# A change to a kernel

A Trainium2 kernel in Tile for eight cores. Each change is traced through the code before it is run; then its result is given, and at the end why.

## The inputs

From the reference program:

~~~python
kernel_name = 'mk_adaln_attn_ffn_d1_seqx_r8_3fd736'
~~~

The reference program's inputs, by name, type and shape, before any split over the cores:

~~~text
x: bfloat16 [4, 256, 256]
cond_2048: bfloat16 [4, 256]
L0_cond_W_ih: bfloat16 [256, 768]
L0_cond_W_hh: bfloat16 [256, 768]
L0_cond_b_ih: bfloat16 [768]
L0_cond_b_hh: bfloat16 [768]
L0_attn_Wq: bfloat16 [256, 2048]
L0_attn_bq: bfloat16 [2048]
L0_attn_Wk: bfloat16 [256, 2048]
L0_attn_bk: bfloat16 [2048]
L0_attn_Wv: bfloat16 [256, 2048]
L0_attn_bv: bfloat16 [2048]
L0_attn_Wo: bfloat16 [2048, 256]
L0_attn_bo: bfloat16 [256]
L0_cond2_W_emb: bfloat16 [256, 512]
L0_cond2_b_emb: bfloat16 [512]
L0_cond2_g_norm: bfloat16 [256]
L0_cond2_W_qkv: bfloat16 [256, 768]
L0_cond2_g_q: bfloat16 [16]
L0_cond2_g_k: bfloat16 [16]
L0_cond2_W_out: bfloat16 [256, 256]
L0_ffn_gate_w: bfloat16 [16, 256]
L0_ffn_expert_gate_up: bfloat16 [16, 352, 256]
L0_ffn_expert_down: bfloat16 [16, 256, 176]
L0_ffn_shared_gate_up: bfloat16 [1408, 256]
L0_ffn_shared_down: bfloat16 [256, 704]
L0_ffn_shared_gate_vec: bfloat16 [1, 256]
~~~

## The kernel

This version passes the check below. Parts that the changes do not touch are left out, as marked.

~~~python
from concourse import mybir
import concourse.bass as bass
import concourse.tile as tile
F32 = mybir.dt.float32
BF = mybir.dt.bfloat16
F16 = mybir.dt.float16
I32 = mybir.dt.int32
AF = mybir.ActivationFunctionType
OP = mybir.AluOpType
AX = mybir.AxisListType
ET = mybir.EngineType
BATCH = ("core_a", "core_b")
T = 256
# ... lines 14 to 18 left out
def kernel(tc, ins, outs):
    nc = tc.nc
    from contextlib import ExitStack
    with ExitStack() as top:
# ... lines 23 to 54 left out
        def load2(name, key, n, S=S):
# ... lines 56 to 126 left out
        mine1 = [S([128, 2, 128], BF, "mine1%d" % i) for i in range(2)]
# ... lines 128 to 137 left out
        cvec = S([128, 2], F32, "cvec")
# ... lines 139 to 142 left out
        wdT = S([128, 28, 256], BF, "wdT")
        rT = S([128, 2, 17], BF, "rT")
        esel = S([128, 28, 128], BF, "esel")
        def build_esel():
            es = esel[:].rearrange("p c r -> p (c r)")
            nc.gpsimd.memset(esel[:], 1.0)
# ... lines 149 to 162 left out
        def loadown(name, key):
            t = S([128, 8], BF, name)
            with nc.allow_non_contiguous_dma(reason="small"):
                nc.gpsimd.dma_start(out=t[:].unsqueeze(2), in_=ins[key].rearrange("(j s p) -> p j s", p=128, s=2)[:, :, bass.ds(par_g, 1)])
# ... lines 167 to 194 left out
        nc.gpsimd.tensor_copy(bof[:], boc[:])
        def late_consts():
            nc.vector.tensor_reduce(ptmp[:], ident[:].rearrange("p (h d) -> p h d", d=16), axis=AX.X, op=OP.max)
            for i in range(2):
                nc.vector.tensor_reduce(par32[:, i:i + 1], ptmp[:, i::2], axis=AX.X, op=OP.max)
            nc.vector.tensor_tensor(gg[:], gqc[:], gkc[:], op=OP.mult)
            nc.vector.tensor_scalar(bqf[:], bqf[:], ISQ, None, op0=OP.mult)
# ... lines 202 to 207 stand in the diff
            Z = pg.tile([128, 2, 256], F32, name="Z")
            N = [pg.tile([128, 128, 4], F32, name="N%d" % i) for i in range(2)]
            UD = pg.tile([128, 512], F32, name="UD")
            U = UD[:, 0:16].rearrange("p (s f) -> p s f", f=4)
            D1 = UD[:, 64:94].rearrange("p (s f) -> p s f", f=10)
            banks = [pg.tile([128, 512], F32, name="bk%d" % i)[:] for i in range(3)]
            nc.vector.memset(UD[:], 0.0)
            D1i = D1[:, 0, :].rearrange("p (c f) -> p c f", c=2)
            nc.vector.tensor_copy(D1i[:, :, 1:4:2], HB[:, 0, 4::5].unsqueeze(2).to_broadcast([128, 2, 2]))
            xtb = S([128, 2, 256], BF, "xtb")
            def setup_x():
                ptx = banks[0].bitcast(BF)[:, 0:512].rearrange("p (a t) -> p a t", t=128)
# ... lines 220 to 223 left out
                nc.vector.tensor_scalar(whh[:, :, 512:768], whh[:, :, 512:768], 0.5, None, op0=OP.mult)
                nc.gpsimd.tensor_copy(xT[:], xtb[:])
            def pre_rz(g, c, i):
# ... lines 227 to 229 left out
                for k in range(2):
                    nc.tensor.matmul(bank[:, c, ts_], wih[:, k, cs:cs + 128], xtb[:, k, ts_], start=(c == 0 and k == 0 and i == 0),
                                     stop=False, skip_group_check=True)
                pre_b(g, c, i)
            def pre_b(g, c, i):
                cs = g * 256 + c * 128
                nc.tensor.matmul((R, Z)[g][:, c, 128 * i:128 * i + 128], brow[:, cs:cs + 128], ones2[:, 0:128], start=False, stop=True,
                                 skip_group_check=True)
            def pre_1(g, c, i, k):
                cs = g * 256 + c * 128
                ts_ = slice(128 * i, 128 * i + 128)
                nc.tensor.matmul((R, Z)[g][:, c, ts_], wih[:, k, cs:cs + 128], xtb[:, k, ts_], start=False, stop=True, skip_group_check=True)
            def pre_n(i, c):
                cs = 512 + c * 128
                tb = slice(128 * i, 128 * i + 128)
                for k in range(2):
                    nc.tensor.matmul(N[i][:, :, 2 * c + 1], wih[:, k, cs:cs + 128], xtb[:, k, tb],
                                     start=(c == 0 and k == 0), stop=False, skip_group_check=True)
                for v in range(2):
                    nc.tensor.matmul(N[i][:, :, 2 * c + v], brow[:, cs:cs + 128], bsel[:, v, :],
                                     start=False, stop=True, skip_group_check=True)
            def mms(t, g, part, rng=(0, 4)):
                for c in range(2):
                    for k in range(2):
# ... lines 254 to 257 left out
                        if g == 2:
                            out = N[t // 128][:, t % 128, 2 * c:2 * c + 2]
                            rhs = rhs.to_broadcast([128, 2])
                        else:
                            out = (R, Z)[g][:, c, t:t + 1]
                        nc.tensor.matmul(out, w, rhs, start=False, stop=True, skip_group_check=True)
            def step(t):
# ... lines 265 to 275 left out
                nc.vector.tensor_tensor_scan(u, E0[:, t % 4, :], N[t // 128][:, t % 128, :], 0.0, op0=OP.mult, op1=OP.add)
                nc.scalar.activation(d1.rearrange("p (c f) -> p c f", c=2)[:, :, 0:3:2],
                                     u[:, 1::2].unsqueeze(2).to_broadcast([128, 2, 2]), AF.Tanh)
                nc.vector.tensor_tensor_scan(HB[:, t + 1, :], D0[:, t % 4, :], d1, 0.0, op0=OP.mult, op1=OP.add)
                if t + 1 < T:
                    nc.vector.tensor_tensor(lo[:, t + 1, :], HB[:, t + 1, 4::5], HV[:, t + 1, 9::10], op=OP.subtract)
                    d1n = D1[:, (t + 1) % 3, :].rearrange("p (c f) -> p c f", c=2)
                    nc.vector.tensor_copy(d1n[:, :, 1:4:2], HB[:, t + 1, 4::5].unsqueeze(2).to_broadcast([128, 2, 2]))
            class Item:
                def __init__(self, eng, ns, fn, need=(), alloc=False, free=0, alt=None):
                    self.opts = [(eng, ns)] + ([alt] if alt else [])
                    self.fn, self.need, self.alloc, self.free = fn, need, alloc, int(free)
            class Stream:
                def __init__(self, items, need=()):
                    self.items, self.need, self.ready, self.eng, self.held = list(items), list(need), 0.0, None, []
                def at(self, eng):
                    if self.eng is None or (self.eng == "P" and eng == "P"):
                        return self.ready
                    return self.ready + (130.0 if self.eng == eng else 200.0) + (200.0 if self.eng == "G" else 0.0)
            bank_t = {}
            def take(st):
                b = min(banks, key=lambda x: bank_t.get(id(x), 0.0))
                banks[:] = [x for x in banks if x is not b]
                st.held.append(b)
                return b
            def shp(b, dims, dt=F32):
                n = 1
                for d in dims:
                    n *= d
                b = (b.bitcast(dt) if dt != F32 else b)[:, 0:n]
                if len(dims) == 2:
                    b = b.rearrange("p (a t) -> p a t", t=dims[1])
                return b
# ... lines 309 to 312 left out
            def tr_streams():
                sts = []
                def mk(kind, p, q):
# ... lines 316 to 318 left out
                    def pe():
                        src = pieces[kind, p]
                        o = box["p"] = shp(take(st), (4, 128), BF)
# ... lines 322 to 328 left out
                    def ev():
                        if kind == "d":
                            nc.scalar.copy(wdT[:, c0:c0 + 2, :], box["p"].rearrange("p (i k) t -> p i (k t)", i=2))
                        else:
                            dst = wgT if kind == "g" else wuT
                            nc.scalar.copy(dst[:, :, c0 * 128:c0 * 128 + 256], box["p"].rearrange("p (k i) t -> p k (i t)", k=2))
                    st.items = [Item("P", 430, pe, alloc=True), Item("A", A_(512), ev, free=True)]
                    return st
                for p in range(7):
                    for kind in "gud":
                        for q in range(2):
                            sts.append(mk(kind, p, q))
                return sts
            def const_stream():
                st = Stream([])
                box = {}
                def a(dc):
                    def f():
                        if dc == 0:
                            box["p"] = shp(take(st), (8,))
                        for h in range(8):
                            nc.tensor.matmul(box["p"][:, dc:dc + 1], wo[:, h, dc * 128:dc * 128 + 128], bvc[:, h:h + 1],
                                             start=(h == 0), stop=(h == 7))
# ... lines 352 to 357 left out
                def b():
                    p = box["p"]
                    nc.vector.tensor_copy(cvec[:], p[:, 0:2])
                    nc.vector.tensor_tensor(Scol[:], p[:, 4:6], bembc[:, 2:4], op=OP.add)
                def b2():
                    p = box["p"]
                    nc.vector.tensor_tensor(Acol[:], p[:, 2:4], bembc[:, 0:2], op=OP.add)
                    nc.vector.scalar_tensor_tensor(Acol[:], Acol[:], 1.0, gnc[:], op0=OP.add, op1=OP.mult)
                def c():
                    p = box["q"] = shp(take(st), (2, 128), BF)
# ... lines 368 to 371 left out
                def e(dc):
                    def f():
                        nc.gpsimd.tensor_scalar(xT[:, dc, :], xT[:, dc, :], cvec[:, dc:dc + 1], bof[:, dc:dc + 1], op0=OP.add, op1=OP.add)
                    return f
                def w(k):
                    def f():
                        nc.gpsimd.tensor_scalar(w2f[:, k, :], wqkv2[:, k, :], Acol[:, k:k + 1], None, op0=OP.mult)
                        nc.gpsimd.tensor_copy(Sb[:, k, :], Scol[:, k:k + 1].to_broadcast([128, 128]))
                    return f
                def g(n0):
                    def f():
                        p = box["r"] = shp(take(st), (256,))
                        for k in range(2):
                            nc.tensor.matmul(p, Sb[:, k, :], wqkv2[:, k, n0:n0 + 256], start=(k == 0), stop=(k == 1))
                    return f
                def g2(n0):
                    def f():
                        nc.scalar.copy(bb[:, n0:n0 + 256], box["r"])
# ... lines 390 to 398 left out
            def proj_streams(a, b, qa, qb, t0):
# ... lines 400 to 412 left out
                    sh = Stream([Item("D", 80, lambda: nc.vector.tensor_copy(HT[:, :, a:b], HB[:, a + 1:b + 1, 4::5].rearrange("p t c -> p c t")))])
# ... lines 414 to 416 left out
                def kproj():
# ... lines 418 to 420 left out
                        def f():
                            if q == 0:
                                box["p"] = shp(take(st), (8, n))
                            for h in range(4 * q, 4 * q + 4):
                                for k in range(2):
                                    nc.tensor.matmul(box["p"][:, h, :], wkk[:, k, h * 128:h * 128 + 128], HT[:, k, a:b], start=(k == 0), stop=(k == 1))
                        return f
                    def ev():
                        nc.vector.tensor_tensor(KT[:, :, a:b], box["p"], bkf[:].unsqueeze(2).to_broadcast([128, 8, n]), op=OP.add)
                    st.items = [Item("P", 214, pe(0), alloc=True), Item("P", 214, pe(1)), Item("D", D_(8 * n), ev, free=True)]
                    return st
                def qproj():
# ... lines 433 to 436 left out
                        def f():
                            if q == 0:
                                box["p"] = shp(take(st), (16, m))
                            for h in range(4 * q, 4 * q + 4):
                                for k in range(2):
                                    nc.tensor.matmul(box["p"][:, h, :], wq[:, k, h * 128:h * 128 + 128], HQ[:, k, 16 * j + qa:16 * j + qb],
                                                     start=(k == 0), stop=(k == 1))
                        return f
                    def ev():
                        nc.vector.scalar_tensor_tensor(QT[:, j, 16 * qa:16 * qb].rearrange("p (i q) -> p q i", q=16), box["p"], ISQ,
                                                       bqf[:].unsqueeze(2).to_broadcast([128, 16, m]), op0=OP.mult, op1=OP.add)
# ... lines 448 to 450 left out
                def vproj(nb):
# ... lines 452 to 458 left out
                    def ev():
                        nc.scalar.copy(VV[:, blk, nb * 256:nb * 256 + 256], box["p"])
# ... lines 461 to 475 left out
            def stack_stream(sk, kq, vs, split=None, qneed=()):
# ... lines 477 to 505 left out
                def qm():
# ... lines 507 to 510 left out
                    for (h0, n, p0, ln, off) in runs:
# ... lines 512 to 515 left out
                        nc.gpsimd.tensor_copy(b["oh"][:, off:off + n * ln].rearrange("p (n s) -> p n s", s=ln),
                                              ident[:, l0:l0 + ln].unsqueeze(1).to_broadcast([128, n, ln]))
                        c += n
                def s_old(lo_, hi_):
                    def f():
                        if lo_ == 0:
                            b["S"] = shp(take(st), (256,))
                        for c in range(lo_, hi_):
                            nc.tensor.matmul(b["S"][0:rows, 0:kold], b["qm"][:, c * 128:c * 128 + rows], KT[:, c, 0:kold],
                                             start=(c == 0), stop=False, skip_group_check=True)
                    return f
                def s_all():
                    b["S"] = shp(take(st), (256,))
                    if full:
                        h, p0, _ = sl[0]
                        nc.tensor.matmul(b["S"][:, 0:nk], QT[:, h, p0:p0 + 128], KT[:, h, 0:nk], start=True, stop=False, skip_group_check=True)
                        nc.tensor.matmul(b["S"][:, 128 * kb:nk], ident[:], cm[:], start=False, stop=True, skip_group_check=True)
                        return
                    for i, (h, p0, _) in enumerate(sl):
                        nc.tensor.matmul(b["S"][32 * i:32 * i + 32, 0:nk], QT[:, h, p0:p0 + 32], KT[:, h, 0:nk],
                                         start=True, stop=False, skip_group_check=True, tile_position=(0, 32 * i))
                    for i, (h, p0, _) in enumerate(sl):
                        l0 = p0 - 128 * kb
                        nc.tensor.matmul(b["S"][32 * i:32 * i + 32, 128 * kb:nk], ident[:, l0:l0 + 32], cm[:],
                                         start=False, stop=True, skip_group_check=True, tile_position=(0, 32 * i))
                def s_new():
                    c = 0
                    for (h0, n, p0, ln, off) in runs:
                        for h in range(h0, h0 + n):
                            nc.tensor.matmul(b["S"][0:rows, kold:T], b["qm"][:, c * 128:c * 128 + rows],
                                             KT[:, h, kold:T], start=False, stop=False, skip_group_check=True)
                            c += 1
                    nc.tensor.matmul(b["S"][0:rows, 128 * kb:nk], b["oh"][:, 0:rows], cm[:], start=False, stop=True, skip_group_check=True)
# ... lines 549 to 551 left out
                def ex():
                    b["P"] = wk.tile([128, 256], BF, name="aP", bufs=6)
                    b["s"] = wk.tile([128, 1], F32, name="asum", bufs=6)
                    nc.scalar.activation(b["P"][0:rows, 0:nk], b["S"][0:rows, 0:nk], AF.Exp, bias=b["nm"][0:rows, :],
                                         accum_out=b["s"][0:rows, :])
                def nrm():
                    b["r"] = wk.tile([128, 1], F32, name="arec", bufs=6)
                    nc.vector.reciprocal(b["r"][0:rows, :], b["s"][0:rows, :])
                    nc.vector.tensor_scalar(b["P"][0:rows, 0:nk], b["P"][0:rows, 0:nk], b["r"][0:rows, :], None, op0=OP.mult)
                def tr():
                    b["pt"] = shp(take(st), (2, 128), BF)
                    for kt in range(nkt):
                        nc.tensor.transpose(b["pt"][:, kt, 0:rows], b["P"][0:rows, 128 * kt:128 * kt + 128], ident[0:rows, 0:rows])
                def tev(eng):
                    b["PT"] = wk.tile([128, 2, 128], BF, name="aPT", bufs=6)
                    (nc.scalar.copy if eng == "A" else nc.vector.tensor_copy)(b["PT"][:, 0:nkt, 0:rows], b["pt"][:, 0:nkt, 0:rows])
                def pv():
                    b["o"] = shp(take(st), (128,))
# ... lines 570 to 573 left out
                def oev():
                    for (h, p0, off, ln, n) in evs:
                        src = b["o"][:, off:off + ln].unsqueeze(1) if n == 1 else \
                            b["o"][:, off:off + n * pitch].rearrange("p (n s) -> p n s", s=pitch)[:, :, 0:ln]
                        nc.vector.tensor_copy(OTA[:, h:h + n, p0:p0 + ln], src)
                if split:
                    items = [Item("G", 200 + 0.6 * nr * 128 + 2 * rows + 150, qm)]
                    for lo_ in range(0, nr, 2):
                        items.append(Item("P", 214 * (min(nr, lo_ + 2) - lo_), s_old(lo_, min(nr, lo_ + 2)), alloc=(lo_ == 0)))
                    items.append(Item("P", 27 * nr + 107, s_new, need=kq))
                else:
                    items = [Item("P", (107 * nkt + 110) if full else 107 * nkt + 450, s_all, alloc=True)]
                items += [Item("D", D_(nk), mx), Item("A", A_(nk) + 190, ex, free=1), Item("D", 330 + nk * 0.3, nrm),
                          Item("P", 107 * nkt, tr, alloc=True), Item("A", A_(rows * nkt), tev, free=1, alt=("D", D_(rows * nkt) * 0.7)),
                          Item("P", 27 * len(pvs) * nkt + 0.84 * rows * nkt * 0.7, pv, need=vs, alloc=True),
                          Item("D", 70 * len(evs) + 1.05 * rows, oev, free=1)]
                st.items = items
                return st
            def send_item(tt):
                def f():
                    with tc.collective(replica_groups=[list(range(8))], shared_outs=[ev1[tt][:]], sems=1) as cc:
                        (recv,) = cc.sems
# ... lines 596 to 602 stand in the diff
                def pe(lst, start):
                    def f():
                        if start:
                            wob["p"] = take(wo_hold).rearrange("p (t c q) -> p t c q", t=2, c=2)
                        for n_, (dc, h, p0, p1) in enumerate(lst):
# ... lines 608 to 620 stand in the diff
                    m = 4 if part == 0 else 16
                    for i in range(0, len(lst), m):
# ... lines 623 to 634 stand in the diff
            qown[8] = (8, 16, 224, (128, 256))
            proj = [proj_streams(ab[0], ab[1], qown[i][0], qown[i][1], qown[i][2]) for i, ab in enumerate(chunks)]
            work, stacks, blk0 = [], [], []
            for i, (a, b) in enumerate(chunks):
                ht, kq, vs = proj[i]
                sks = make_stacks(a, b, qown[i][3], i < 8)
                vs_of = lambda sk: vs if i < 7 else ([] if sk["kb"] == 0 else proj[8][2])
                sts = [stack_stream(sk, kq, vs_of(sk)) for sk in sks]
                blk0 += [st for sk, st in zip(sks, sts) if sk["kb"] == 0]
                stacks.append(sts)
                work.append((b, ht + kq[::-1] + vs + sts if i < 7 else ht + kq[::-1] + sts))
            old8 = stack_stream(dict(kb=1), proj[8][1], proj[8][2], split=248, qneed=[q for j in range(7) for q in proj[j][1]])
            stacks[8].append(old8)
            wo_hold = Stream([])
            before = [st for s_ in stacks[:7] for st in s_]
            w0 = wo_stream(0, [([(dc, h, 0, 128) for dc in range(2) for h in range(7)], before),
                               ([(dc, 7, 0, 128) for dc in range(2)], blk0)])
            w0_first = [w0[0]]
# ... lines 653 to 660 stand in the diff
            WIN = {"P": (-420, 225), "A": (-140, 700), "D": (345, 850), "G": (0, 1290)}
            cur = {"P": 0.0, "A": 0.0, "D": 0.0, "G": 0.0}
            LAT = 205.0
            def issued(st):
                return not st.items
            def place(now, windowed, nact):
                for e in cur:
                    cur[e] = max(cur[e], now + WIN[e][0])
                while True:
                    for q in (hi_q, lo_q):
                        for st in [st for st in q if issued(st)]:
                            q.remove(st)
                    best = None
                    n_ = 0
                    for pr, st in enumerate(hi_q + lo_q):
                        low = pr >= len(hi_q)
                        it = st.items[0]
                        if not all(issued(d) for d in st.need) or not all(issued(d) for d in it.need):
                            continue
                        n_ += 1
                        if n_ > nact:
                            break
                        if it.alloc and len(banks) <= (1 if low and len(hi_q) else 0):
                            continue
                        for eng, ns in it.opts:
                            rdy = max(d.at(eng) for d in [st] + list(st.need) + list(it.need))
                            if it.alloc:
                                rdy = max(rdy, min(bank_t.get(id(x), 0.0) for x in banks))
                            t0 = max(cur[eng], rdy)
                            if windowed:
                                w0_, w1_ = now + WIN[eng][0], now + WIN[eng][1]
                                if eng == "G":
                                    if t0 > w1_:
                                        continue
                                elif t0 + ns > w1_ and not (ns > w1_ - w0_ and t0 <= w0_ + 1):
                                    continue
                            key = (t0 if len(it.opts) == 1 else t0 + ns - min(o[1] for o in it.opts), pr)
                            if best is None or key < best[0]:
                                best = (key, st, it, t0, eng, ns)
                    if best is None:
                        return
                    _, st, it, t0, eng, ns = best
                    if len(it.opts) > 1:
                        it.fn(eng)
                    else:
                        it.fn()
                    st.items.pop(0)
                    cur[eng] = t0 + ns
                    st.ready, st.eng = t0 + ns, eng
                    for _ in range(it.free):
                        bank_t[id(st.held[0])] = t0 + ns + LAT
                        banks.append(st.held.pop(0))
# ... lines 713 to 721 left out
            tail_q = []
# ... lines 723 to 727 left out
            def add(items, need=()):
                st = Stream(items, need)
                tail_q.append(st)
                return st
            rsA = S([128, 2], F32, "rsA")
            def tile_streams(tt, sent, after=()):
                sq = S([128, 2, 128], BF, "sq%d" % tt)
                x1b = S([128, 2, 128], BF, "x1b%d" % tt)
                ln = S([128, 17], F32, "ln%d" % tt)
                rs = rsA[:, tt:tt + 1]
                rk = S([128, 16], F32, "rk%d" % tt)
                mk_ = S([128, 16], F32, "mk%d" % tt)
                kf = S([128, 256], F32, "kf%d" % tt)
                sqk = S([128, 256], F32, "sqk%d" % tt)
                kn = S([128, 256], BF, "kn%d" % tt)
                box = {}
                def x1():
                    nc.vector.tensor_tensor(x1T[:, tt, :, :].rearrange("p a b -> p (a b)").unsqueeze(1).unsqueeze(1),
                                            xs[:, tt, :, :].rearrange("p a b -> p (a b)").unsqueeze(1).unsqueeze(1),
                                            ev1[tt][:].rearrange("p (c s) f -> p c s f", s=2)[:, bass.ds(pair, 1), bass.ds(other, 1), :], op=OP.add)
                def fsq():
                    nc.scalar.activation(sq[:], x1T[:, tt, :, :], AF.Square)
                def ss():
                    box["ss"] = shp(take(t2), (1,))
                    for k in range(2):
                        nc.tensor.matmul(box["ss"], sq[:, k, :], onesm[:, 0:1], start=(k == 0), stop=(k == 1))
                def fms():
                    nc.vector.tensor_scalar(ln[:, 0:1], box["ss"], 1.0 / 256, 1e-6, op0=OP.mult, op1=OP.add)
                def fpw():
                    nc.gpsimd.tensor_tensor(rs, ln[:, 0:1], mhalf[:, 0:1], op=OP.pow)
                def fmk():
                    nc.vector.tensor_scalar(ln[:, 1:17], mk_[:], 1.0 / 16, 1e-6, op0=OP.mult, op1=OP.add)
                def fpk():
                    nc.gpsimd.tensor_tensor(rk[:], ln[:, 1:17], mhalf[:, 0:1].to_broadcast([128, 16]), op=OP.pow)
                def fln():
                    nc.scalar.activation(ln[:, 0:1], box["ss"], AF.Sqrt, scale=1.0 / 256, bias=eps1[:, 0:1])
                def frs():
                    nc.vector.reciprocal(rs, ln[:, 0:1])
                def fb():
                    nc.vector.tensor_copy(x1b[:], x1T[:, tt, :, :])
                def mm(key, st_get, n0):
                    def f():
                        p = box[key] = shp(take(st_get()), (256,))
                        for k in range(2):
                            nc.tensor.matmul(p, x1b[:, k, :], w2f[:, k, n0:n0 + 256], start=(k == 0), stop=(k == 1))
                    return f
                def fk():
                    nc.vector.scalar_tensor_tensor(kf[:], box["k"], rs, bb[:, 256:512], op0=OP.mult, op1=OP.add)
                def fsk():
                    nc.scalar.activation(sqk[:], kf[:], AF.Square)
                def fred():
                    nc.vector.tensor_reduce(mk_[:], sqk[:].rearrange("p (h d) -> p h d", d=16), axis=AX.X, op=OP.add)
                def flk():
                    nc.scalar.activation(ln[:, 1:17], mk_[:], AF.Sqrt, scale=1.0 / 16, bias=eps1[:, 0:1])
# ... lines 782 to 830 left out
            xo = S([128, 256], F32, "xo")
# ... lines 832 to 850 left out
                def f(eng):
                    if eng == "A":
                        nc.scalar.activation(qT[i][:], qb["t"], AF.Copy, scale=par32[:, i:i + 1])
                    else:
                        nc.vector.tensor_scalar(qT[i][:], qb["t"], par32[:, i:i + 1], None, op0=OP.mult)
# ... lines 856 to 891 left out
            def att(hp):
# ... lines 893 to 895 left out
                def f_s():
# ... lines 897 to 900 left out
                    nc.vector.tensor_reduce(nmx2[:, hp, :], box["S"], axis=AX.X, op=OP.max, negate=True)
                def f_e(i):
                    def f():
                        nc.scalar.activation(Pt[hp][:, i, :], box["S"][:, i, :], AF.Exp, bias=nmx2[:, hp, i:i + 1])
                    return f
                def f_t():
                    box["t"] = shp(take(st), (4, 128), BF)
# ... lines 908 to 910 left out
                def f_c(eng):
                    (nc.scalar.copy if eng == "A" else nc.vector.tensor_copy)(PTt[hp], box["t"])
                def f_v():
                    if OW[g] is None:
                        OW[g] = shp(take(ow[g]), (8, 17))
# ... lines 916 to 919 left out
                st.items = [Item("P", 330, f_s, alloc=True), Item("D", 600, f_m), Item("A", 358 + 1283 * (hp == 0), f_e(0)),
                            Item("A", 358, f_e(1), free=1), Item("P", 430, f_t, alloc=True), Item("D", 331, f_c, free=1, alt=("A", 478)),
                            Item("P", 110, f_v, need=[v0, v1], alloc=(hp % 4 == 0))]
                exps.append(Stream([], []))
                last_e = st.items[3]
                fn = last_e.fn
                last_e.fn = lambda: (fn(), exps[hp].__setattr__("ready", 0.0), exps[hp].items.clear())
                exps[hp].items = [None]
# ... lines 928 to 931 left out
            tail_q += hp_st
            xst = Stream([], [k1])
            xst.items = [Item("G", 350, f_xown), Item("P", 900, f_xt, need=hp_st[2:3], alloc=True), Item("A", 264, f_xo, free=1)]
            tail_q.append(xst)
# ... lines 936 to 940 left out
            def o_stream(g):
                st = ow[g]
                st.need = hp_st[4 * g:4 * g + 4]
# ... lines 944 to 947 left out
                def f_o():
                    nc.vector.tensor_tensor(o32[:, cs].rearrange("p (h d) -> p h d", d=16), OW[g][:, :, 0:16],
                                            rl[:, 8 * g:8 * g + 8].unsqueeze(2).to_broadcast([128, 8, 16]), op=OP.mult)
                def f_h():
                    nc.scalar.copy(ohl[:, 0, cs], o32[:, cs])
                def f_l():
                    nc.vector.tensor_tensor(ohl[:, 1, cs], o32[:, cs], ohl[:, 0, cs], op=OP.subtract)
                def f_t():
                    box["t"] = shp(take(st), (2, 128), BF)
# ... lines 957 to 960 left out
                st.items = [Item("D", 85, f_r), Item("D", 205, f_o, free=1), Item("A", 170, f_h), Item("D", 205, f_l),
                            Item("P", 215, f_t, alloc=True), Item("D", 205, f_c, free=1)]
                return st
            o_st = [o_stream(0), o_stream(1)]
            tail_q += o_st
# ... lines 966 to 968 left out
            def f_y(g):
                def f():
                    if g == 0:
                        yb["y"] = shp(take(ys), (2, 128))
                    p = yb["y"]
                    for c in range(2):
                        nc.tensor.matmul(p[:, c, :], wout2[:, g, 128 * c:128 * c + 128], oT[:, 0, g, :], start=(g == 0 and c == 0), stop=True,
                                         skip_group_check=True)
                    for v in range(2):
                        nc.tensor.matmul(p[:, g, :], ident[:], oT[:, v, g, :], start=False, stop=True, skip_group_check=True)
                return f
            def f_yh():
                nc.scalar.copy(yT[:], yb["y"])
# ... lines 982 to 984 left out
            ys.items = [Item("P", 430, f_y(0), need=o_st[0:1], alloc=True), Item("P", 430, f_y(1), need=o_st[1:2]), Item("A", 264, f_yh)]
            yl = add([Item("D", 335, f_yl)], [ys])
            tail_q.append(ys)
            lg = S([128, 17], F32, "lg")
            mx8 = S([128, 8], F32, "mx8")
            nmx = S([128, 1], F32, "nmx")
            ee = S([128, 16], F32, "ee")
            em = S([128, 16], F32, "em")
            sg_ = S([128, 1], F32, "sg_")
            es_ = S([128, 2], F32, "es_")
# ... lines 995 to 1000 stand in the diff
                for i, yy in enumerate((yT, yTl)):
                    for k in range(2):
                        nc.tensor.matmul(p, yy[:, k, :], rT[:, k, :], start=(i == 0 and k == 0), stop=(i == 1 and k == 1))
            def f_cp():
                nc.vector.tensor_copy(lg[:], rb["l"])
            def f_mx():
                nc.vector.max(out=mx8[:], in_=lg[:, 0:16])
            def f_nm():
                nc.vector.tensor_scalar(nmx[:], mx8[:, 0:1], -0.5, None, op0=OP.mult)
            def f_ee():
                nc.scalar.activation(ee[:], lg[:, 0:16], AF.Tanh, scale=0.5, bias=nmx[:, 0:1])
            def f_sg():
                nc.scalar.activation(sg_[:], lg[:, 16:17], AF.Tanh, scale=0.5)
            def f_e1():
                nc.vector.tensor_scalar(em[:], ee[:], -1.0, 1.0, op0=OP.mult, op1=OP.add)
            def f_e2():
                nc.vector.reciprocal(em[:], em[:])
            def f_e3():
                nc.vector.scalar_tensor_tensor(ee[:], ee[:], 1.0, em[:], op0=OP.add, op1=OP.mult)
            def f_em():
                nc.vector.scalar_tensor_tensor(em[:], lg[:, 0:16], mx8[:, 3:4], ee[:], op0=OP.is_ge, op1=OP.mult)
            def f_warm():
                nc.scalar.activation(sg_[:], eps1[:, 0:1], AF.Silu)
            def f_es():
                nc.vector.tensor_reduce(es_[:, 0:1], em[:], axis=AX.X, op=OP.add)
# ... lines 1026 to 1034 stand in the diff
            def f_cT():
                nc.vector.tensor_copy(cwT[:], rb["t"])
            rt0 = Stream([Item("A", 1350, f_warm)], exps)
            tail_q.insert(tail_q.index(o_st[0]), rt0)
            rt = Stream([], [ys, yl, rt0])
            rt.items = [Item("P", 110, f_lg, alloc=True), Item("D", 82, f_cp, free=1), Item("D", 85, f_mx), Item("D", 69, f_nm), Item("A", 200, f_ee)]
            tail_q.append(rt)
            rt2 = add([Item("A", 100, f_sg), Item("D", 69, f_c2)], [rt])
            rt4 = Stream([], [rt])
            rt3 = Stream([], [rt4])
            rt4.items = [Item("D", 77, f_e1), Item("D", 169, f_e2), Item("D", 85, f_e3), Item("D", 146, f_em), Item("D", 85, f_es), Item("D", 75, f_er), Item("D", 138, f_cw)]
            tail_q.append(rt4)
            rt3.items = [Item("P", 60, f_ct, need=[rt2], alloc=True), Item("D", 131, f_cT, free=1)]
            tail_q.append(rt3)
            sg, t1s, hhs, cwb = (ffn_t[7 * i:7 * i + 7] for i in range(4))
            mine = S([128, 2, 128], BF, "mine")
            accb = {}
            def gate(cg):
                st = Stream([], [ys])
                box = {}
                def f_g(w, key):
                    def f():
                        o = box[key] = shp(take(st), (4, 128))
                        for i in range(4):
                            c = cg * 4 + i
                            for k in range(2):
                                nc.tensor.matmul(o[:, i, :], w[:, k, c * 128:c * 128 + 128], yT[:, k, :], start=(k == 0), stop=(k == 1))
                    return f
                def f_s():
                    nc.scalar.activation(sg[cg], box["g"], AF.Silu)
# ... lines 1065 to 1071 stand in the diff
                box = {}
# ... lines 1073 to 1111 stand in the diff
            with tc.manual_schedule(engines={ET.PE, ET.Activation, ET.DVE, ET.Pool}):
                setup_x()
                for c in range(2):
                    pre_rz(0, c, 0)
                for c in range(2):
                    pre_n(0, c)
                for c in range(2):
                    pre_rz(1, c, 0)
                for c in range(2):
                    lo_q.append(Stream([Item("P", 330, lambda c=c: pre_rz(0, c, 1))]))
                for c in range(2):
                    for k in range(2):
                        lo_q.append(Stream([Item("P", 400, lambda c=c, k=k: pre_1(1, c, 1, k))]))
                    lo_q.append(Stream([Item("P", 400, lambda c=c: pre_b(1, c, 1))]))
                for c in range(2):
                    lo_q.append(Stream([Item("P", 430, lambda c=c: pre_n(1, c))]))
                for t in range(T):
                    step(t)
                    now = STEP * (t + 1)
                    if t == 130:
                        banks.append(N[0][:].rearrange("p a b -> p (a b)"))
# ... lines 1133 to 1136 left out
                    for i, (b, wk_) in enumerate(work):
                        if b == t + 1 and i < 8:
                            wk_[0].ready = now
                            hi_q += wk_
                            if i == 6:
                                hi_q += [old8, w0[0], w1[0]]
                            if i == 7:
                                hi_q += list(w0[1:]) + [x0]
                    if 2 <= t < T - 1:
                        place(now, True, 4)
                banks += [R[:].rearrange("p a b -> p (a b)"), Z[:].rearrange("p a b -> p (a b)"), N[1][:].rearrange("p a b -> p (a b)")]
                for st in proj[8][0]:
                    st.ready = STEP * T
                keep = [st for st in hi_q if not issued(st)]
                crit = [old8, w0[0], w1[0]]
                hi_q[:] = work[8][1] + crit + proj[8][2] + [st for st in keep if not any(st is c for c in crit)]
                hi_q += list(w1[1:]) + ([x0] if not any(st is x0 for st in hi_q) else []) + [x1_] + tail_q
                place(STEP * T, False, 1000)
                assert not hi_q and not lo_q, (len(hi_q), len(lo_q), len(banks))
# ... lines 1156 to 1158 left out
        with tc.collective(replica_groups=[list(range(8))], shared_outs=[e[:] for e in every], sems=2) as cc:
            for v in range(2):
                cc.remote_dma_broadcast_einops(every[v][:], mine[:, v, :], remote_sem=cc.sems[v], repeat="R p f -> S p R f")
# ... lines 1162 to 1165 left out
~~~

## The check

Each version is built for the chip and then run in the instruction-level simulator with its race detector on. The run must end, and the outputs must be finite and agree with the reference within bounds. A version can fail by a data race, a semaphore race, a deadlock, NaN or inf, wrong values, a read of memory that it has not written, or a refusal by the build. The simulator fills memory that was never written with NaN and refuses most reads of bytes that still belong to an earlier tile. Tile gives a tile its slot at its first write; tiles of one tag take their slots in the order in which the code first writes them, while other ready work may be reordered; a deadlock over slots is found when the kernel is built.

## Change 1, to the kernel above

~~~diff
--- before.py
+++ after.py
@@ -202,6 +202,8 @@
         for p in range(7):
             for kind in "gud":
                 load_piece(kind, p)
+        for i in range(1, 4):
+            nc.sync.dma_start(out=esel[32 * i:32 * i + 32, i::4, :], in_=esel[0:32, i::4, :])
         with ExitStack() as ph:
             pg = ph.enter_context(tc.tile_pool(name="pg", bufs=1, space=bass.MemoryType.PSUM))
             R = pg.tile([128, 2, 256], F32, name="R")
@@ -596,7 +598,7 @@
                         cc.remote_dma_broadcast_einops(ev1[tt][:], mine1[tt][:].rearrange("p a b -> p (a b)"), remote_sem=recv,
                                                        repeat="R p f -> S p R f")
                         cc.wait_inc(recv, 16, acquire=[ev1[tt][:]])
-                return Item("G", 2500, f)
+                return Item("G", 1900, f)
             wob = {}
             def wo_stream(tt, parts):
                 st = Stream([])
@@ -608,13 +610,8 @@
                             nc.tensor.matmul(wob["p"][:, tt, dc, p0:p1], wo[:, h, dc * 128:dc * 128 + 128], OTA[:, h, 128 * tt + p0:128 * tt + p1],
                                              start=(start and n_ == 0), stop=True, skip_group_check=True)
                     return f
-                def ev(dc):
-                    def f():
-                        if dc == 0:
-                            nc.scalar.activation(mine1[tt][:, 0, :], wob["p"][:, tt, 0, :], AF.Identity, bias=cvec[:, 0:1])
-                        else:
-                            nc.vector.tensor_scalar(mine1[tt][:, 1, :], wob["p"][:, tt, 1, :], cvec[:, 1:2], None, op0=OP.add)
-                    return f
+                def ev():
+                    nc.vector.tensor_tensor(mine1[tt][:], wob["p"][:, tt, :, :], cvec[:].unsqueeze(2).to_broadcast([128, 2, 128]), op=OP.add)
                 def ev2():
                     nc.vector.tensor_tensor(xs[:, tt, :, :], wob["p"][:, tt, :, :], xT[:, :, 128 * tt:128 * tt + 128], op=OP.add)
                 for part, (lst, need) in enumerate(parts):
@@ -623,12 +620,11 @@
                         sub = lst[i:i + m]
                         first = tt == 0 and part == 0 and i == 0
                         st.items.append(Item("P", sum(max(27, 0.84 * (r[3] - r[2])) for r in sub), pe(sub, first), need=need, alloc=first))
-                e0 = Stream([Item("A", 251, ev(0))], [st])
-                e1 = Stream([Item("D", 205, ev(1))], [st])
+                e1 = Stream([Item("D", 335, ev)], [st])
                 e2 = Stream([], [st, e1])
                 e2.items = [Item("D", D_(256), ev2, free=int(tt == 1))]
                 e2.held = wo_hold.held
-                return st, e0, e1, e2
+                return st, e1, e2
             chunks = [(32 * i, 32 * i + 32) for i in range(7)] + [(224, 248), (248, 256)]
             qown = {i: (0, 16, 32 * i, (0, 32 * i + 32)) for i in range(7)}
             qown[7] = (0, 8, 224, (0, 128))
@@ -653,8 +649,8 @@
             w1 = wo_stream(1, [([(dc, h, 0, 96) for dc in range(2) for h in range(7)], before),
                                ([(dc, h, 96, 128) for dc in range(2) for h in range(7)], stacks[7] + [old8]),
                                ([(dc, 7, 0, 128) for dc in range(2)], stacks[8])])
-            x0 = Stream([send_item(0)], list(w0[1:3]) + [old8])
-            x1_ = Stream([send_item(1)], list(w1[1:3]) + [x0])
+            x0 = Stream([send_item(0)], [w0[1], old8])
+            x1_ = Stream([send_item(1)], [w1[1], x0])
             hi_q = []
             lo_q = []
             STEP = 1285.0
@@ -995,6 +991,7 @@
             cw = S([128, 128], BF, "cw")
             cwT = S([128, 128], BF, "cwT")
             nc.gpsimd.memset(cw[:], 0.0)
+            cw4 = cw[:].rearrange("p (j e) -> p j e", e=32)
             rb = {}
             def f_lg():
                 p = rb["l"] = shp(take(rt), (17,))
@@ -1026,9 +1023,9 @@
             def f_er():
                 nc.vector.reciprocal(es_[:, 1:2], es_[:, 0:1])
             def f_cw():
-                nc.vector.tensor_scalar(cw[:, 0:16], em[:], es_[:, 1:2], None, op0=OP.mult)
+                nc.vector.tensor_scalar(cw4[:, :, 0:16], em[:].unsqueeze(1).to_broadcast([128, 4, 16]), es_[:, 1:2], None, op0=OP.mult)
             def f_c2():
-                nc.vector.tensor_scalar(cw[:, 16:17], sg_[:], 0.5, 0.5, op0=OP.mult, op1=OP.add)
+                nc.vector.tensor_scalar(cw4[:, :, 16:17], sg_[:].unsqueeze(1).to_broadcast([128, 4, 1]), 0.5, 0.5, op0=OP.mult, op1=OP.add)
             def f_ct():
                 rb["t"] = shp(take(rt3), (128,), BF)
                 nc.tensor.transpose(rb["t"], cw[:], ident[:])
@@ -1065,7 +1062,7 @@
                 def f_1():
                     nc.vector.tensor_tensor(t1s[cg], box["u"], sg[cg], op=OP.mult)
                 st.items = [Item("P", 560, f_g(wgT, "g"), alloc=True), Item("P", 560, f_g(wuT, "u"), alloc=True),
-                            Item("A", 478, f_s, need=[rt0], free=1), Item("D", 602, f_1, need=[rt4], free=1)]
+                            Item("A", 478, f_s, need=[rt0], free=1), Item("D", 602, f_1, need=[rt], free=1)]
                 return st
             def comb(cg, gst):
                 st = Stream([], [rt3])
@@ -1073,39 +1070,38 @@
                 def f_p():
                     o = box["c"] = shp(take(st), (4, 128))
                     for i in range(4):
-                        nc.tensor.matmul(o[:, i, :], esel[:, cg * 4 + i, :], cwT[:], start=True, stop=True)
+                        nc.tensor.matmul(o[:, i, :], esel[32 * i:32 * i + 32, cg * 4 + i, :], cwT[32 * i:32 * i + 32, :], start=True, stop=True)
                 def f_b():
                     nc.scalar.copy(cwb[cg], box["c"])
                 def f_h():
                     nc.vector.tensor_tensor(hhs[cg], cwb[cg], t1s[cg], op=OP.mult)
                 def f_d(v):
                     def f():
-                        if cg == 0:
-                            accb[v] = shp(take(fins[v]), (128,))
+                        if cg == 0 and v == 0:
+                            accb["p"] = shp(take(fins[0]), (256,))
                         for i in range(4):
                             c = cg * 4 + i
-                            nc.tensor.matmul(accb[v], hhs[cg][:, i, :], wdT[:, c, 128 * v:128 * v + 128], start=(c == 0), stop=(c == 27))
+                            nc.tensor.matmul(accb["p"][:, 128 * v:128 * v + 128], hhs[cg][:, i, :], wdT[:, c, 128 * v:128 * v + 128],
+                                             start=(c == 0 and v == 0), stop=(c == 27), skip_group_check=True)
                     return f
                 st.items = [Item("P", 270, f_p, alloc=True), Item("A", 478, f_b, free=1), Item("D", 331, f_h, need=[gst])]
                 for v in range(2):
-                    d = Stream([Item("P", 270, f_d(v), alloc=(cg == 0))], [st] + ([prev_d[v][-1]] if cg else []) + (prev_d[0][6:] if v and cg == 0 else []))
+                    d = Stream([Item("P", 270, f_d(v), alloc=(cg == 0 and v == 0))], [st] + ([prev_d[v][-1]] if cg else []) + (prev_d[0][-1:] if v else []))
                     prev_d[v].append(d)
                 return st
             prev_d = [[], []]
             fins = [Stream([]), Stream([])]
             g_st = [gate(cg) for cg in range(7)]
             c_st = [comb(cg, g_st[cg]) for cg in range(7)]
-            prev_d[1][0].need = [c_st[0], prev_d[0][6]]
             for cg in range(7):
-                tail_q += [prev_d[0][cg], c_st[cg], g_st[cg]]
-            tail_q += prev_d[1]
+                tail_q += [prev_d[0][cg], prev_d[1][cg], c_st[cg], g_st[cg]]
             def f_mine(v):
                 def f():
-                    nc.vector.tensor_tensor(mine[:, v, :], accb[v], xo[:, 128 * v:128 * v + 128], op=OP.add)
+                    nc.vector.tensor_tensor(mine[:, v, :], accb["p"][:, 128 * v:128 * v + 128], xo[:, 128 * v:128 * v + 128], op=OP.add)
                 return f
             for v in range(2):
                 fins[v].need = [prev_d[v][6], xst]
-                fins[v].items = [Item("D", 205, f_mine(v), free=1)]
+                fins[v].items = [Item("D", 205, f_mine(v))]
                 tail_q.append(fins[v])
             trs = tr_streams()
             late_q = []
~~~

### Trace

1. The hunks in order.
- The `esel` DMAs: three sync-queue copies from partitions 0..31 to 32i..32i+31, chunks `i::4`.
- `send_item`: the cost 2500 becomes 1900, a number for `place` only.
- `ev`: one Vector add replaces an ACT and a DVE item; it writes `mine1[tt]`, shape [128,2,128], from `wob["p"]` and `cvec`.
- `wo_stream` now returns three streams, and the needs of `x0` and `x1_` shrink to match.
- `cw4`: a view of `cw` as [128,4,32]. `f_cw` and `f_c2` write four copies of the 17 columns.
- `gate`: `f_1` needs `rt` in place of `rt4`.
- `f_p`: K goes from 128 to 32, with operands at partitions 32i and output `o[:, i, :]`.
- `f_d`, `f_mine`, `fins`: two accumulators in one PSUM bank, with reordered streams.

2. The `esel` copy. For i=1, `esel[32:64, 1::4, :]` takes chunks 1, 5, ..., 25, seven of them. The source `esel[0:32, 1::4, :]` has the same shape, [32,7,128]. i=3 takes 3, ..., 27, also seven. Source and destination partitions are disjoint, and dim 0 alone steps partitions. The three DMAs write different partitions and only read 0..31, so they do not conflict with each other. The copy needs `build_esel` to have been traced earlier. Its call is in left-out lines, so that is not decided here. The body that fills the selector after `memset(esel[:], 1.0)` is also left out.

3. The new `ev`. Operand `wob["p"][:, tt, :, :]` is PSUM [128,2,128]; `cvec[:].unsqueeze(2).to_broadcast([128, 2, 128])` is fp32 SBUF; the output is SBUF bf16. That is one PSUM input, which is legal. Are the values the same? c=0 adds `cvec[:,0]` and c=1 adds `cvec[:,1]`, as before. `cvec` is written by `b()` in `const_stream` and read here as a tile access, so the dependency is tracked if it is traced first. The old bias reads were in the same position of the stream.

4. Return indices. `w0 = (st, e1, e2)`. `w0[1]` is `e1`, the writer of `mine1[0]`, and `x0` needs it. `list(w0[1:])` queues e1 and e2. `w1[1:]` likewise. e2 needs `[st, e1]` and frees `wo_hold.held` once, for tt==1. The bank is returned once, as before. No item is left unqueued.

5. `cw4`. `nc.gpsimd.memset(cw[:], 0.0)` covers all 128 columns, so columns 17..31 of each block are zero. `f_cw` writes j=0..3, e=0..15 with input `em` broadcast [128,4,16]; `f_c2` writes e=16, shape [128,4,1], from `sg_` broadcast to the same shape. The transpose puts cw column 32j+e on partition 32j+e of `cwT`. So `cwT[32i:32i+17]` holds the weights for every i, and the rest of each block is zero. This agrees with `esel[32i:32i+32, cg*4+i, :]`, whose rows are a copy of rows 0..31. Was the old contraction confined to those rows? `cw` had only columns 0..16 nonzero, so yes. The arithmetic agrees.

6. `gate` now needs `rt`. `f_1` reads `box["u"]` and `sg[cg]`, neither produced by rt4. Only the placement changes.

7. The accumulators. `accb["p"] = shp(take(fins[0]), (256,))` is half a bank. Trip cg=0, v=0, c=0: `start=True` clears the bits of the whole bank and writes columns 0..127. c=1..3 add. Could v=1 start before that clear? Its stream needs `prev_d[0][-1:]`, which at construction is the v=0 stream just appended. Then v=1, c=0 has start False; the bits on columns 128..255 are clear, so it overwrites. The middle trip cg=3 adds c=12..15 to both halves. The last, c=27, closes each. No later `start` touches this bank, since it is held by `fins[0]` and never released. K=128 here, so there is one row tile, and TensorE order suffices. The accumulation is sound.

8. `f_mine(0)` may be traced before v=1's last matmuls. It reads the same bank from DVE while PE may write other columns. Tile's bank tracker serializes same-bank pairs of two engines, which closes that. Dropping `free=1` on both fins keeps one bank out of the pool, where the old code held two during accumulation. With three base banks plus R, Z, N0 and N1, there is no greater shortage.

9. `tail_q` order: `prev_d[0][cg], prev_d[1][cg], c_st[cg], g_st[cg]` enters all 28 streams. The needs are acyclic: d1[cg] needs d0[cg], d0[cg] needs comb[cg] and d0[cg-1].

10. Now `f_p`. `o = box["c"] = shp(take(st), (4, 128))` is 4·128·4 = 2048 bytes, exactly one bank. i=0 reads `esel[0:32, 0, :]` and `cwT[0:32, :]`, which is row tile 0, and writes columns 0..127. i=1 reads partitions 32..63, row tile 32, and writes columns 128..255 of the same bank. i=2 and i=3 are row tiles 64 and 96, with columns 256..383 and 384..511. M is 128, so all four write all four quadrants.

11. Is there an order among those four? The row position follows the operands' start partitions, so these are distinct row groups and run concurrently: the Trainium skill (TensorE: Matmul & The Clock Gate) gives starts about 4 ns apart. The Trainium skill (PSUM — Partial Sum Buffer) says that two TensorE writes from different row tiles of one tiling mode into one bank × quadrant collide, with error 1004 at four or more fp32 columns; here there are 128. Does Tile separate them? For two TensorE instructions it gives queue order only, which is not enough across row tiles. They are consecutive in one `for i in range(4)` loop, with no wait between and disjoint columns, so no data dependency arises either. The old form used K=128, a single row tile.

12. Does the existing `s_all` use the same thing harmlessly? Its `tile_position=(0, 32 * i)` names column tiles writing disjoint partitions, a different case. It offers no cover for `f_p`.

13. Weighing. The unseen point is where `build_esel` is called. The values in `f_p` would be right if the matmuls ran one at a time. What is met on every schedule is the four row-tile writes to one bank, on the first `comb` and on each of the seven. The forecast is a PSUM bank conflict, reported as a race in `f_p`.

Verdict before the run: it fails with a data race (chance of passing: 7 in 100).

### Result

The version failed with a data race.

~~~text
concourse.bass_interp.WorkerRaceCondition: Worker process crashed during simulation: 1 (exit code 1), 2 (exit code 1), 3 (exit code 1), 4 (exit code 1), 5 (exit code 1), 6 (exit code 1), 7 (exit code 1), 8 (exit code 1)
Worker 1 raised bass_rust.PsumBankConflict: PSUM bank conflict (core 0): PE WRITE(R_316) and the earlier PE WRITE(R_316) both use PSUM bank 0, partitions 0-31, and nothing orders them: the earlier instruction is PE instruction #14728 and engine PE is only synchronized with PE instructions through #14694. PSUM collision: two Tensor Engine matmuls from different row tiles (stationary operands at SBUF partitions 0 and 32, tiling mode 32x128) write the same PSUM bank quadrant (partitions 0-127 and 0-127) without ordering. The PE array runs different row tiles of one tiling mode concurrently; on tr [cut]
Prior Instruction I-10041 :  PE Matmult wait:S[DVE_88]>=1238 out=[dt.float32@R_316_set:[[512, 128], [1, 128]]] in=[dt.bfloat16@cwT_387_set:[[128, 32], [1, 128]], dt.bfloat16@esel_204_set:[[3584, 32], [1, 128]]] start_tensor_calc=True stop_tensor_calc=True tile_size=(32, 128) tile_position=(0, 0) ldweights=False  layer=timed_kernel
Current Instruction I-10042 :  PE Matmult out=[dt.float32@R_316_set+128:[[512, 128], [1, 128]]] in=[dt.bfloat16@cwT_387_set+4096:[[128, 32], [1, 128]], dt.bfloat16@esel_204_set+114816:[[3584, 32], [1, 128]]] start_tensor_calc=True stop_tensor_calc=True tile_size=(32, 128) tile_position=(32, 0) ldweights=False  layer=timed_kernel
Prior Instruction Traceback:
File "kernel.py", line 1150, in kernel
place(STEP * T, False, 1000)
File "kernel.py", line 702, in place
it.fn()
File "kernel.py", line 1073, in f_p
nc.tensor.matmul(o[:, i, :], esel[32 * i:32 * i + 32, cg * 4 + i, :], cwT[32 * i:32 * i + 32, :], start=True, stop=True)
~~~

## Trying a fix

Step 11 found it: the message's I-10041 and I-10042 are `f_p` at i=0 and i=1, tile positions (0, 0) and (32, 0), in bank 0 of `R_316`. Each `comb` bank can be kept to one row tile: `cg` chooses it, with `esel` copied to match.

~~~diff
--- before.py
+++ after.py
@@ -204,5 +204,5 @@
                 load_piece(kind, p)
         for i in range(1, 4):
-            nc.sync.dma_start(out=esel[32 * i:32 * i + 32, i::4, :], in_=esel[0:32, i::4, :])
+            nc.sync.dma_start(out=esel[32 * i:32 * i + 32, 4 * i:, :], in_=esel[0:32, 4 * i:, :])
         with ExitStack() as ph:
             pg = ph.enter_context(tc.tile_pool(name="pg", bufs=1, space=bass.MemoryType.PSUM))
@@ -1071,5 +1071,6 @@
                     o = box["c"] = shp(take(st), (4, 128))
                     for i in range(4):
-                        nc.tensor.matmul(o[:, i, :], esel[32 * i:32 * i + 32, cg * 4 + i, :], cwT[32 * i:32 * i + 32, :], start=True, stop=True)
+                        nc.tensor.matmul(o[:, i, :], esel[32 * (cg % 4):32 * (cg % 4) + 32, cg * 4 + i, :],
+                                         cwT[32 * (cg % 4):32 * (cg % 4) + 32, :], start=True, stop=True)
                 def f_b():
                     nc.scalar.copy(cwb[cg], box["c"])
~~~

Each `comb` now writes its bank from one row tile; a bank passes to another only after ACT has read it. For `cg` 1, 2, 3, 5 and 6 the chunks lie in the copied range `4 * i:`, and 0 and 4 use partitions 0 to 31. No bank or SBUF space is added. The unseen call of `build_esel` and a fault later in the tail, in the shared accumulator or the final sends, remain the risks. Chance of passing: 82 in 100.

The patched version passed the check.

The pass confirms that one row tile per `comb` bank cures the reported conflict; the patched version was not run on a chip. All seven `cg` still contract over 32 rows. The overlap of four row tiles within one `comb` is given up. The copies grow from seven chunks each to 24, 20 and 16, more than the matmuls read there: 8, 8 and 4.

## Why change 1 failed

The deciding rule is in the message and in the Trainium skill (PSUM — Partial Sum Buffer): TensorE writes from different row tiles of one tiling mode into one bank and quadrant need an order that the queue does not give. Before the change `f_p` used all 128 rows, a single row tile, which protected the same bank and columns. A chip is harmed too: the skill gives a collision, error 1004 at four or more fp32 columns, and here there are 128.

The trace in hindsight. The forecast was right, and by the reported cause; steps 10 and 11 decided it. Step 8 is false in "where the old code held two during accumulation": the old second accumulator waited for `prev_d[0][6]`, so one bank was held while the first half accumulated, and two at most afterwards, until `f_mine(0)` freed the first. Step 2 left open where `build_esel` is called. The patched version keeps DMAs from `esel[0:32, ...]` at the same place and passes. The shared accumulator bank of step 7 and the narrowed needs of step 4 also remain in the patched version.

To carry over. When matmuls use different row tiles of one tiling mode, as when a full-height matmul is split into K=32 slices at different start partitions, check that no two of them write the same PSUM bank and quadrant without a wait or an explicit drain, even in disjoint columns; TensorE queue order does not cover different row tiles of one tiling mode.
